# A change to a kernel

A Trainium2 kernel in raw Bass. Each change is traced through the code before it is run; then its result is given, and at the end why.

## The inputs

From the reference program:

~~~python
kernel_name = 'mk_prb_d1_jaxref_r8_1b6516'
~~~

The reference program's inputs, by name, type and shape:

~~~text
L0_attn_hidden_states: float32 [8, 256, 256]
L0_attn_W_in: float32 [256, 8512]
L0_attn_conv_w: float32 [4352, 4]
L0_attn_conv_b: float32 [4352]
L0_attn_A: float32 [64]
L0_attn_D: float32 [64]
L0_attn_dt_bias: float32 [64]
L0_attn_norm_w: float32 [4096]
L0_attn_W_out: float32 [4096, 256]
L0_ffn_W1: float32 [6, 1024, 256]
L0_ffn_B1: float32 [6, 1024]
L0_ffn_W2: float32 [6, 256, 1024]
L0_ffn_B2: float32 [6, 256]
L0_ffn_LN_G: float32 [5, 256]
L0_ffn_LN_B: float32 [5, 256]
~~~

## The kernel

This version passes the check below. Parts that the changes do not touch are left out, as marked.

~~~python
from collections import namedtuple
from contextlib import ExitStack
import concourse.bass as bass
from concourse import mybir
F32 = mybir.dt.float32
F32R = mybir.dt.float32r
ALU = mybir.AluOpType
ACT = mybir.ActivationFunctionType
P = 128
SEQ = 256
NSEQ = 8
TOK = NSEQ * SEQ
TILES = TOK // P
DM = 256
KD = DM // P
DI = 4096
NCT = DI // P
PAIRS = NCT // 2
HD = 64
HPT = P // HD
NH = DI // HD
TAPS = 4
BLK = 512
NB = TOK // BLK
TPB = BLK // P
SPB = BLK // SEQ
LW = SEQ + P
HID = 1024
KH = HID // P
NL = 6
EPS = 1e-5
TINY = 1.2e-38
CAP = 80.0
BG_BLOCK = NB - 1
HB = 4
LAG = 2
SPLITS = 3
# ... lines 38 to 46 stand in the diff
    scratch = lambda name, shape, dt=F32: nc.dram_tensor(name, shape, dt, kind="Internal").ap()
    dram = Scratch(cs=scratch("cs_rows", [NH, TOK]), xn=scratch("xn_rows", [TOK, DM]),
                   xs=scratch("xn_split", [2, P, KD, TOK]),
                   wsplit=scratch("w_split", [NCT, P, 2, 2 * KD * P]),
                   osplit=scratch("o_split", [PAIRS, P, 2, 2 * DM]),
                   decs=scratch("dec_units", [NCT, P, SPB * HPT * LW]),
                   fin=scratch("ffn_rows", [TOK, DM]))
    tiled = lambda ap: ap.rearrange("(t p) d -> p t d", p=P)
    with ExitStack() as ctx:
        def sb(name, shape, dt=F32):
            return ctx.enter_context(nc.sbuf_tensor(name, shape, dt))
        ident = sb("ident", [P, P])
        xhi = sb("xhi", [P, KD, TOK], F32R)
        xlo = sb("xlo", [P, KD, TOK], F32R)
        gmat = sb("gmat", [P, NSEQ, LW])
        tokpar = sb("tokpar", [P, TILES, NH])
# ... lines 63 to 81 stand in the diff
        sb = lambda name, shape, dt=F32: ctx.enter_context(nc.sbuf_tensor("prep_" + name, shape, dt))
        sem = lambda name: ctx.enter_context(nc.semaphore("prep_" + name))
        hid = sb("hid", [P, TILES, DM])
        stats = sb("stats", [P, TILES, 6])
        mv = sb("mv", [P, TILES, 2])
        vare = sb("vare", [P, TILES])
        rstd = sb("rstd", [P, TILES])
        mhalf = sb("mhalf", [P, TPB])
# ... lines 90 to 102 left out
        wraw = sb("wraw", [P, 2 * KD * P])
        whi = sb("whi", [P, 2 * KD, P], F32R)
        wlo = sb("wlo", [P, 2 * KD, P], F32R)
        conv = sb("conv", [P, TAPS + 1])
        w1tiles = first.raw[:, 0:KD * HID].rearrange("p (k m) -> p k m", k=KD)
# ... lines 108 to 124 left out
        hi_done = sem("hi_done")
# ... lines 126 to 135 left out
        u_done = sem("u_done")
# ... lines 137 to 151 left out
        tr_done = sem("tr_done")
        tr_copied = sem("tr_copied")
        tokpar_done = sem("tokpar_done")
        block = ctx.enter_context(nc.Block())
        @block.sync
        def _(sp):
            for b in range(NB):
                sp.dma_start(hid[:, b * TPB:(b + 1) * TPB, :],
                             tiled(hidden)[:, b * TPB:(b + 1) * TPB, :]).then_inc(hid_in[b], 16)
                if b == 0:
                    sp.dma_start(ident[:], ident_in).then_inc(const_in, 16)
                if b == 1:
                    sp.dma_start(bc_raw, w_bcdt).then_inc(bc_in, 16)
            for dst, src in ((par, dt_par), (cbc, conv_bc), (mask, mask_in)):
# ... lines 166 to 172 stand in the diff
                             hid[:, b * TPB:(b + 1) * TPB, :]).then_inc(xn_out, 16)
            sp.wait_ge(cs_done, NSEQ)
            sp.dma_start(dram.cs, dtcs[HD:P, :]).then_inc(cs_out, 16)
            sp.wait_ge(xn_out, 16 * NB)
            sp.wait_ge(cs_out, 16)
        @block.gpsimd
        def _(pool):
            pool.memset(mhalf[:], -0.5).then_inc(mhalf_set, 1)
            pool.memset(tiny[:], TINY).then_inc(tiny_set, 1)
            pool.wait_ge(mhalf_set, 1)
            for b in range(NB):
                pool.wait_ge(vare_done, b + 1)
                pool.tensor_tensor(rstd[:, b * TPB:(b + 1) * TPB], vare[:, b * TPB:(b + 1) * TPB],
                                   mhalf[:], ALU.pow).then_inc(rstd_done, 1)
                if b == 1:
                    pool.wait_ge(bc_hi_done, 1)
                    pool.tensor_tensor(bc_lo[:], bc_raw, bc_hi[:].bitcast(F32),
                                       ALU.subtract).then_inc(bc_split, 1)
            pool.wait_ge(w_hi_done, 1)
            pool.tensor_tensor(wlo[:].rearrange("p k m -> p (k m)"), wraw[:],
                               whi[:].rearrange("p k m -> p (k m)").bitcast(F32),
                               ALU.subtract).then_inc(w_lo_done, 1)
            pool.memset(ones[:], 1.0).then_inc(ones_set, 1)
            for b in range(NB):
                c = slice(b * BLK, (b + 1) * BLK)
                pool.wait_ge(ln_done, b + 1)
                pool.tensor_tensor(u[:, c], w[:, c], u[:, c], ALU.subtract).then_inc(log_done, 1)
                pool.wait_ge(log_done, b + 1)
                pool.wait_ge(v_done, b + 1)
                pool.tensor_tensor(u[:, c], v[:, c], u[:, c], ALU.add
                                   ).then_inc(softplus_done, 1)
            for j in range(KH):
                pool.wait_ge(first.hi_done, j + 1)
                hj = slice(j * P, (j + 1) * P)
                pool.tensor_tensor(first.lo[:, :, hj], w1tiles[:, :, hj],
                                   first.hi[:, :, hj].bitcast(F32),
                                   ALU.subtract).then_inc(first.split, 1)
            for b in range(NB):
                t = slice(b * TPB, (b + 1) * TPB)
                pool.wait_ge(tr_copied, b + 1)
                pool.tensor_tensor(tokpar[:, t, :], tokraw[:, t, 0:NH], tokraw[:, t, NH:],
                                   ALU.add).then_inc(tokpar_done, 1)
        @block.tensor
        def _(pe):
# ... lines 217 to 280 left out
        def _(act):
            def conv0(n):
                m, b = n // NB, n % NB
                act.wait_ge(proj_done, NB + n + 1)
                act.activation(bct[:, m, b * BLK:(b + 1) * BLK], bank[(NB + n) % 8][:], ACT.Identity,
                               bias=cbc[:, m, TAPS:TAPS + 1],
                               scale=cbc[:, m, TAPS - 1:TAPS]).then_inc(conv0_done, 1)
            for b in range(NB):
                if b == 1:
                    act.wait_ge(bc_in, 16)
                    act.copy(bc_hi[:], bc_raw).then_inc(bc_hi_done, 1)
                for k in range(KD):
                    act.wait_ge(xt_done, KD * b + k + 1)
# ... lines 294 to 300 stand in the diff
                c = slice(b * BLK, (b + 1) * BLK)
                act.wait_ge(proj_done, b + 1)
                act.activation(u[:, c], bank[b][:], ACT.Abs, bias=par[:, 0:1]).then_inc(abs_done, 1)
                act.activation(v[:, c], bank[b][:], ACT.Relu, bias=par[:, 0:1]).then_inc(v_done, 1)
                for j in (2 * b, 2 * b + 1):
                    hj = slice(j * P, (j + 1) * P)
                    act.copy(first.hi[:, :, hj], w1tiles[:, :, hj]).then_inc(first.hi_done, 1)
# ... lines 308 to 331 left out
            for b in range(NB):
                c = slice(b * BLK, (b + 1) * BLK)
                act.wait_ge(softplus_done, b + 1)
                act.activation(dtcs[0:HD, c], u[0:HD, c], ACT.Ln,
                               bias=tiny[0:HD, :]).then_inc(logdt_done, 1)
# ... lines 337 to 351 left out
        def _(dve):
# ... lines 353 to 439 left out
def project(pe, dst, w_hi, w_lo, xhi, xlo, b):
    cols = slice(b * BLK, (b + 1) * BLK)
# ... lines 442 to 445 left out
def load_rows(sp, cs_dram, srow, srow_in, c, b):
    for h in range(HPT):
        sp.dma_start(srow[:, b, h, :],
                     cs_dram[HPT * c + h:HPT * c + h + 1, b * BLK:(b + 1) * BLK]
                     .partition_broadcast(P)).then_inc(srow_in[b], 16)
def conv_tap(dve, dst, src, weight, k):
    d = dst.rearrange("p (s t) -> p s t", t=SEQ)
    s = src.rearrange("p (s t) -> p s t", t=SEQ)
    return dve.scalar_tensor_tensor(d[:, :, k:SEQ], s[:, :, 0:SEQ - k], weight, d[:, :, k:SEQ],
                                    ALU.mult, ALU.add)
def wait_past(eng, sem, count):
# ... lines 457 to 494 stand in the diff
        srow_in = [sem(f"srow_in{i}") for i in range(NB - 1)]
# ... lines 496 to 505 left out
        floor_set = sem("floor_set")
# ... lines 507 to 517 left out
        o_added = sem("o_added")
# ... lines 519 to 537 stand in the diff
                sp.dma_start(wlo[:, e].rearrange("p k m -> p (k m)").bitcast(F32), dram.wsplit[c][:, 1]).then_inc(w_in[e], 16)
            def load_o(q):
                e = q % 2
                sp.dma_start(ohi[:, e].rearrange("p e d -> p (e d)").bitcast(F32), dram.osplit[q][:, 0]).then_inc(o_in[e], 16)
                sp.dma_start(olo[:, e].rearrange("p e d -> p (e d)").bitcast(F32), dram.osplit[q][:, 1]).then_inc(o_in[e], 16)
# ... lines 543 to 557 stand in the diff
                if c + 1 < NCT:
                    for b in range(COMPUTED):
                        sp.wait_ge(dec_done, SPB * (COMPUTED * c + b + 1))
                        load_rows(sp, dram.cs, srow, srow_in, c + 1, b)
                        if b == 1 and 1 <= c < NCT - 2:
                            sp.wait_ge(conv_done, NB * (c + 1))
                            sp.dma_start(conv[:, c % 2], conv_par[c + 2]).then_inc(conv_in[c % 2], 16)
                            sp.wait_ge(pz_done, NB * (c + 1))
                            load_w(c + 2)
# ... lines 567 to 572 stand in the diff
                if c % 2 and c >= 5:
# ... lines 574 to 576 left out
            sp.dma_start(fin, tiled(dram.fin)).then_inc(fin_in, 16)
            for b in range(NB):
                sp.wait_ge(out_rows, TPB * (b + 1))
# ... lines 580 to 587 stand in the diff
                if not 0 <= c < NCT:
# ... lines 589 to 591 left out
                pool.tensor_tensor(glo[:, t.par, cols(b)], yg[:, b, :],
# ... lines 593 to 609 left out
            def step(c):
# ... lines 611 to 624 left out
            steps(step)
            pool.wait_ge(pool_set, 2)
            for half in range(2):
# ... lines 628 to 639 stand in the diff
                    pe.wait_ge(conv_done, NB * t.c + b - 1)
                else:
                    wait_past(pe, z_done, NB * t.c + b - 1)
                project(pe, pa[b % 2], whi[:, t.par, 0:KD], wlo[:, t.par, 0:KD], xhi, xlo,
# ... lines 644 to 665 left out
            def outputs(c, b, s):
# ... lines 667 to 678 left out
                for j, i, m in ((0, slice(o, o + SEQ), slice(0, SEQ)),
                                (1, slice(o + P, o + SEQ), slice(SEQ, LW))):
                    for h in range(HPT):
                        hp = slice(h * HD, (h + 1) * HD)
                        last = pe.matmul(py[b % 2][hp, i], xtok[:, b % 2, 2 * s + j, hp],
                                         ring(c, b)[:, s, h, m], start=(j == 0), stop=(j == 1))
                last.then_inc(y_done, 1)
            def output_rows(c, k):
# ... lines 687 to 692 stand in the diff
                wait_past(pe, o_added, 2 * NB * q + 2 * b + i - 1)
                for t in (2 * i, 2 * i + 1):
                    dst = po[i][:, (t % 2) * DM:(t % 2 + 1) * DM]
                    r = slice((b * TPB + t) * P, (b * TPB + t + 1) * P)
# ... lines 697 to 712 left out
            def step(c):
# ... lines 714 to 737 left out
                output_rows(c - 1, 0)
# ... lines 739 to 747 stand in the diff
                t = tile_of(c)
# ... lines 749 to 753 left out
                act.activation(xt[t.par][:, cols(b)], pa[b % 2], ACT.Identity,
                               bias=conv[:, t.par, TAPS:TAPS + 1],
                               scale=conv[:, t.par, TAPS - 1:TAPS]).then_inc(conv0_done, 1)
# ... lines 757 to 770 left out
            def decays(c, b, s):
# ... lines 772 to 782 left out
                for h in range(HPT):
                    act.activation(ring(c, b)[:, s, h, P:SEQ], srow[:, b, h, i1:i1 + P], ACT.Exp,
                                   bias=tokpar[:, tile, HPT * c + h:HPT * c + h + 1], scale=-1.0)
                d = ring(c, b)[:, s].rearrange("p h (k i) -> p h k i", i=P)[:, :, 0:3:2, :]
                act.activation(d, d, ACT.Exp, scale=-1.0).then_inc(dec_done, 1)
            def square(c, b):
# ... lines 789 to 793 left out
                if c == 0:
                    act.activation(sqacc[:, cols(b)], yg[:, b, :], ACT.Square).then_inc(sq_done, 1)
# ... lines 796 to 798 left out
            def copy_tokens(c, b):
                if not 0 <= c < NCT:
# ... lines 801 to 806 stand in the diff
                         ).then_inc(xtok_copied, 1)
            def high(c, b):
# ... lines 809 to 813 left out
                act.copy(ghi[:, t.par, cols(b)], yg[:, b, :]).then_inc(ghi_done, 1)
            def step(c):
# ... lines 816 to 842 left out
                silu_x(c + 1, 1)
# ... lines 844 to 851 stand in the diff
                t = tile_of(c)
                before, done = [(conv0_done, tap1_done), (tap1_done, tap2_done),
                                (tap2_done, conv_done)][k - 1]
# ... lines 855 to 867 stand in the diff
                for h in range(HPT):
                    first = SEQ if s == 0 else P
                    for j, i, k in ((0, slice(i0, i0 + first), slice(0, first)),
                                    (1, slice(i0 + P, i0 + SEQ), slice(SEQ, LW))):
# ... lines 872 to 898 left out
            def add_rows(c, k):
# ... lines 900 to 902 left out
                m = 2 * NB * q + 2 * b + i
# ... lines 904 to 909 stand in the diff
                    dve.tensor_tensor(rows, po[i][:], rows, ALU.add).then_inc(o_added, 1)
            def mean_squares(half):
                t = slice(half * TILES // 2, (half + 1) * TILES // 2)
                dve.wait_ge(ms_done, half + 1)
                dve.tensor_scalar(meansq[:, t], pt[:, t], 1.0 / DI, EPS, ALU.mult,
                                  ALU.add).then_inc(ms_copied, 1)
# ... lines 916 to 922 left out
            def step(c):
# ... lines 924 to 952 left out
                taps(c + 2, 1, 3)
# ... lines 954 to 987 stand in the diff
        p3 = ps("p3")
        floor = ps("floor")
        rows2 = [p2[t // 2][:, t % 2 * DM:(t % 2 + 1) * DM] for t in range(TPB)]
# ... lines 991 to 997 stand in the diff
        w2_split = sem("w2_split")
        grow_in = sem("grow_in")
        brow_done = sem("brow_done")
        first_done = sem("first_done")
        gelu_done = sem("gelu_done")
# ... lines 1003 to 1025 stand in the diff
        oraw_in = sem("bg_oraw_in")
        scaled_o = sem("bg_scaled_o")
        bhi_done = sem("bg_hi_done")
        blo_done = sem("bg_lo_done")
        split_out = [sem(f"bg_split_out{i}") for i in range(SPLITS)]
        bg_arg_done = sem("bg_arg_done")
# ... lines 1032 to 1041 stand in the diff
            n, j = max(m, 0) // KH, m % KH
            i = table.get((n % NB, j)) if m >= 0 else None
# ... lines 1044 to 1054 left out
        def before(l, b):
            if b == 0:
                return (l - 1, NB - 1) if l else None
            return (l, b - 1) if l < NL - 1 else None
# ... lines 1059 to 1066 stand in the diff
                             ).then_inc(split_out[n % SPLITS], 16)
                sp.dma_start(shape(dst[:, 1]), low.bitcast(F32)).then_inc(split_out[n % SPLITS], 16)
            def stored(n):
                sp.wait_ge(split_out[n % SPLITS], 32 * (n // SPLITS + 1))
            def load_w(c):
                sp.dma_start(wraw[:, c % SPLITS], w_xz[c]).then_inc(wraw_in[c % SPLITS], 16)
            def load_o(q):
                sp.dma_start(oraw[:], w_out[q]).then_inc(oraw_in, 16)
# ... lines 1075 to 1081 left out
            sp.dma_start(grow[:, 2, :], b2[0:1, :].partition_broadcast(P)).then_inc(grow_in, 16)
            sp.dma_start(res[:], tiled(dram.xn)).then_inc(res_in, 16)
            load_srow(1)
            sp.dma_start(gbc[:], ln_cols).then_inc(const_in, 16)
# ... lines 1086 to 1088 left out
            load_o(0)
# ... lines 1090 to 1096 stand in the diff
                                             b2[l + 1:l + 2, :])):
                        sp.dma_start(grow[:, i, :], row.partition_broadcast(P)).then_inc(grow_in, 16)
                    sp.dma_start(w2raw[:], w2[l + 1]).then_inc(w2_in, 16)
                if l == 0 and j == 3:
                    cols = slice(b * BLK, (b + 1) * BLK)
# ... lines 1102 to 1130 left out
                for s in range(SPB):
                    for k in units(m, s + 3):
                        sp.wait_ge(bg_g_done, SPB * k + s + 1)
                        sp.dma_start(dram.decs[k][:, s * HPT * LW:(s + 1) * HPT * LW],
                                     unit[:, k % 2, s].rearrange("p h i -> p (h i)")
                                     ).then_inc(unit_out[k % 2][s], 16)
            slots(step)
            for s in range(SPB):
                sp.wait_ge(unit_out[0][s], 8 * NCT)
# ... lines 1140 to 1158 stand in the diff
                pool.tensor_tensor(w1lo[:, :, hj], w1tiles[:, :, hj], w1hi[:, :, hj].bitcast(F32),
                                   ALU.subtract).then_inc(w1_split, 1)
            def w2_lo(l, j):
                pool.wait_ge(w2_hi_done, KH * l + j + 1)
# ... lines 1163 to 1194 left out
            def step(m, l, b, j):
# ... lines 1196 to 1219 left out
                if l == NL - 1 and (b, j) in HIDDEN_SLOTS:
                    i = HIDDEN_SLOTS.index((b, j))
                    r = res[:, i * TPB:(i + 1) * TPB, :]
                    pool.wait_ge(hid_in[i % 2], 16 * (i // 2 + 1))
# ... lines 1224 to 1231 stand in the diff
                    pe.wait_ge(w1_split, KH * l + j + 1)
                if j == 0 and l:
                    pe.wait_ge(xlo_done, KD * (n - NB + 1))
                wait_past(pe, hlo_done, KH * n + j - HB + 1)
                hj = slice(j * P, (j + 1) * P)
                project(pe, p1[j % HB][:], w1hi[:, :, hj], w1lo[:, :, hj], xhi, xlo,
                        b).then_inc(first_done, 1)
            def transposes(l, b, k):
                n = NB * l + b
                if k == 0:
                    pe.wait_ge(norm_done, TPB * (n + 1))
                wait_past(pe, xlo_done, KD * n + k)
                for t in range(TPB):
                    last = pe.transpose(p3[:, t * P:(t + 1) * P],
                                        u[:, b % 2, t, k * P:(k + 1) * P], ident[:])
                last.then_inc(tr_done, 1)
            def second_product(l, b, j):
                n = NB * l + b
                if b == 0:
                    pe.wait_ge(w2_split, KH * l + j + 1)
                pe.wait_ge(hlo_done, KH * n + j + 1)
                for t in range(TPB):
                    if j == 0 and t % 2 == 0:
                        wait_past(pe, u_done, TPB * (n - 1) + t + 2)
                    dst = rows2[t]
                    k = slice(t * P, (t + 1) * P)
                    pe.matmul(dst, hhi[:, j, k], w2hi[:, j, :], start=(j == 0 and t % 2 == 0), stop=False)
                    pe.matmul(dst, hhi[:, j, k], w2lo[:, j, :], start=False, stop=False)
# ... lines 1260 to 1268 stand in the diff
                elif l < NL - 1:
# ... lines 1270 to 1278 stand in the diff
                act.wait_ge(first_done, m + 1)
                act.activation(p1[j % HB][:], p1[j % HB][:], ACT.Gelu,
                               bias=b1c[:, j:j + 1]).then_inc(gelu_done, 1)
                act.wait_ge(gelu_done, m + 1)
                wait_past(act, second_done, m - KH + 1)
                act.copy(hhi[:, j, :], p1[j % HB][:]).then_inc(hhi_done, 1)
            def x_hi(l, b, k):
# ... lines 1286 to 1289 left out
                act.copy(xhi[:, k, b * BLK:(b + 1) * BLK], p3[:]).then_inc(xhi_done, 1)
            def w1_hi(l, j):
                hj = slice(j * P, (j + 1) * P)
                act.copy(w1hi[:, :, hj], w1tiles[:, :, hj]).then_inc(w1_hi_done, 1)
# ... lines 1294 to 1300 stand in the diff
                act.wait_ge(wraw_in[k % SPLITS], 16 * ((k - 1) // SPLITS + 1))
                wait_past(act, split_out[n % SPLITS], 32 * (n // SPLITS))
                act.copy(bhi[:, n % SPLITS], wraw[:, k % SPLITS]).then_inc(bhi_done, 1)
            def split_o(k):
                n, q = splits(k), k // 2
                act.wait_ge(oraw_in, 16 * (q + 1))
                for e in range(2):
                    act.activation(oraw[:, e, 0:DM], oraw[:, e, 0:DM], ACT.Identity,
                                   scale=oraw[:, e, DM:DM + 1]).then_inc(scaled_o, 1)
# ... lines 1310 to 1313 left out
            def decays(k):
                act.wait_ge(bg_arg_done, SPB * (k + 1))
# ... lines 1316 to 1319 left out
            for j in range(KH):
                hidden_tile(0, 0, j)
                w2_hi(0, j)
# ... lines 1323 to 1329 stand in the diff
                    biases(l + 1)
                if b < NB - 1:
# ... lines 1332 to 1336 left out
                if b == 3 and not last:
                    act.wait_ge(second_done, KH * (NB * l + b) + j + 1)
# ... lines 1339 to 1345 left out
                    if k % 2:
                        split_o(k)
# ... lines 1348 to 1355 stand in the diff
                dve.tensor_tensor(hlo[:, j, :], p1[j % HB][:], hhi[:, j, :].bitcast(F32),
                                  ALU.subtract).then_inc(hlo_done, 1)
            def sums(l, b):
                n = NB * l + b
                dve.wait_ge(res_done, n + 1)
                if n >= 2:
                    dve.wait_ge(tr_done, KD * (n - 1))
                    dve.wait_ge(res_done, NB + n - 1)
# ... lines 1364 to 1383 left out
            def x_full(l, b, k):
# ... lines 1385 to 1387 left out
                dve.wait_ge(tr_done, KD * n + k + 1)
                col = 2 * KD * l + k
                dve.tensor_scalar(p3[:], p3[:], gbc[:, col:col + 1],
                                  gbc[:, col + KD:col + KD + 1], ALU.mult,
                                  ALU.add).then_inc(xf_done, 1)
            def x_lo(l, b, k):
                n = NB * l + b
                dve.wait_ge(xhi_done, KD * n + k + 1)
# ... lines 1396 to 1408 stand in the diff
                wait_past(dve, unit_out[k % 2][s], 16 * (k // 2))
                for hd in range(HPT):
                    i0 = s * SEQ
                    for jt, i, seg in ((0, slice(i0, i0 + SEQ), slice(0, SEQ)),
                                       (1, slice(i0 + P, i0 + SEQ), slice(SEQ, LW))):
# ... lines 1414 to 1420 left out
            dve.memset(floor[:, 0:1], -CAP).then_inc(floor_set, 1)
            dve.wait_ge(floor_set, 1)
            for j in range(KH - LAG):
                h_lo(j)
            def step(m, l, b, j):
                last = l == NL - 1
                prior = before(l, b)
                if j == 0:
# ... lines 1429 to 1435 stand in the diff
                    x_lo(*older(l, b), 1)
                if prior and j == 1:
                    normalised(*prior)
                if m + KH - LAG < NL * NB * KH:
# ... lines 1440 to 1444 left out
                for s in range(SPB):
# ... lines 1446 to 1452 stand in the diff
    from concourse.bass_utils import run_bass_kernel_spmd
    a = {k: np.asarray(v) for k, v in inputs.items()}
    def cols(x, n):
# ... lines 1456 to 1459 left out
    conv = np.concatenate([a["L0_attn_conv_w"], a["L0_attn_conv_b"][:, None]], axis=1)
    conv = conv.reshape(NCT + 2, P, TAPS + 1)
    w1 = a["L0_ffn_W1"].transpose(0, 2, 1).reshape(NL, KD, P, HID).transpose(0, 2, 1, 3)
# ... lines 1463 to 1465 left out
    ln_cols = np.stack([a["L0_ffn_LN_G"].reshape(NL - 1, KD, P), a["L0_ffn_LN_B"].reshape(NL - 1, KD, P)],
                       axis=1)
    arrays = dict(
        hidden=a["L0_attn_hidden_states"].reshape(TOK, DM),
        w_bcdt=np.concatenate([dt, dt, bc], axis=2),
        w_xz=xz.transpose(2, 0, 1, 3).reshape(NCT, P, 2 * KD * P),
        conv_par=conv[:NCT],
        d_par=np.repeat(a["L0_attn_D"], HD).reshape(NCT, P, 1),
        conv_bc=np.moveaxis(conv[NCT:], 0, 1),
        dt_par=np.stack([np.tile(a["L0_attn_dt_bias"], 2), np.tile(a["L0_attn_A"], 2)], axis=1),
        w_out=np.concatenate([a["L0_attn_W_out"], a["L0_attn_norm_w"][:, None]], axis=1)
        .reshape(NCT // 2, 2, P, DM + 1).transpose(0, 2, 1, 3),
        w1=np.concatenate([w1.reshape(NL, P, KD * HID), b1], axis=2),
        w2=a["L0_ffn_W2"].transpose(0, 2, 1).reshape(NL, KH, P, DM).transpose(0, 2, 1, 3),
        b2=a["L0_ffn_B2"],
        ln_g=a["L0_ffn_LN_G"],
        ln_b=a["L0_ffn_LN_B"],
        ln_cols=np.moveaxis(ln_cols, 3, 0).reshape(P, -1),
# ... lines 1484 to 1495 left out
~~~

## The check

Each version is built for the chip and then run in the instruction-level simulator with its race detector on. The run must end, and the outputs must be finite and agree with the reference within bounds. A version can fail by a data race, a semaphore race, a deadlock, NaN or inf, wrong values, a read of memory that it has not written, or a refusal by the build. The simulator fills memory that was never written with NaN and refuses most reads of bytes that still belong to an earlier tile.

## Change 1, to the kernel above

~~~diff
--- before.py
+++ after.py
@@ -38,9 +38,13 @@
 WEIGHT_SLOTS = {(0, 2): 0, (0, 6): 1, (1, 2): 2, (1, 6): 3, (2, 2): 4, (3, 2): 5}
 UNIT_SLOTS = {(0, 2): 0, (0, 4): 1, (1, 2): 2, (1, 4): 3, (2, 3): 4, (3, 3): 5}
 TILES_PER_LAYER = 6
+SLOTS = NL * NB * KH
 HIDDEN_SLOTS = [(0, 3), (0, 5), (1, 1), (1, 4)]
 Scratch = namedtuple("Scratch", "cs xn xs wsplit osplit decs fin")
-W1 = namedtuple("W1", "raw hi lo loaded hi_done split")
+W1 = namedtuple("W1", "raw hi lo bias loaded hi_done split")
+Handover = namedtuple("Handover", "rows_read rows_stored x_back scaled transposed hidden_added res_done units_stored")
+Programs = namedtuple("Programs", "sync gpsimd tensor scalar vector last_rows back rows_out")
+Small = namedtuple("Small", "meansq mhalf rms onesq")
 Stages = namedtuple("Stages", "px_done pz_done conv0_done tap1_done tap2_done conv_done x_done z_done")
 def build(nc, hidden, w_bcdt, conv_bc, dt_par, w_xz, conv_par, d_par, w_out,
           w1, w2, b2, ln_g, ln_b, ln_cols, ident_in, mask_in, out):
@@ -63,19 +67,49 @@
         xt0 = sb("xt0", [P, TOK])
         zt0 = sb("zt0", [P, TOK])
         stages = Stages(*[ctx.enter_context(nc.semaphore(name)) for name in Stages._fields])
+        conv = sb("mix_conv", [P, 2, TAPS + 1])
+        dcol = sb("mix_dcol", [P, 2, 1])
+        small = Small(meansq=sb("mix_meansq", [P, TILES]), mhalf=sb("mix_mhalf", [P, TILES]),
+                      rms=sb("mix_rms", [P, TILES]), onesq=sb("mix_onesq", [P, 2]))
+        b1raw = sb("b1raw", [P, KH])
+        sem = lambda name: ctx.enter_context(nc.semaphore(name))
         with ExitStack() as early:
-            w1raw = early.enter_context(nc.sbuf_tensor("w1raw", [P, KD * HID + KH], F32))
+            w1raw = early.enter_context(nc.sbuf_tensor("w1raw", [P, KD * HID], F32))
             w1hi = early.enter_context(nc.sbuf_tensor("w1hi", [P, KD, HID], F32R))
             w1lo = early.enter_context(nc.sbuf_tensor("w1lo", [P, KD, HID], F32R))
-            w1_in = early.enter_context(nc.semaphore("w1_in"))
-            w1_hi_done = early.enter_context(nc.semaphore("w1_hi_done"))
-            w1_split = early.enter_context(nc.semaphore("w1_split"))
-            first = W1(w1raw, w1hi, w1lo, w1_in, w1_hi_done, w1_split)
+            first = W1(w1raw, w1hi, w1lo, b1raw, sem("w1_in"), sem("w1_hi_done"), sem("w1_split"))
             prepare(nc, hidden, dram, w_bcdt, conv_bc, dt_par, mask_in, ident_in, ident,
                     xhi, xlo, gmat, tokpar, w_xz, conv_par, xt0, zt0, stages, w1, first, tiled)
-            mlp(nc, hidden, dram, w1, w2, b2, ln_g, ln_b, ln_cols, w_xz, w_out, ident, xhi, xlo,
-                gmat, tokpar, first, tiled)
-        mix(nc, dram, conv_par, d_par, ident, xhi, xlo, gmat, tokpar, xt0, zt0, stages, out, tiled)
+            handover = Handover(*[sem(f"handover_{name}") for name in Handover._fields])
+            feed = mlp(nc, ctx, hidden, dram, w1, w2, b2, ln_g, ln_b, ln_cols, w_xz, w_out, ident, xhi, xlo,
+                       gmat, tokpar, first, tiled, handover)
+        mixer = mix(nc, ctx, dram, conv_par, d_par, ident, xhi, xlo, gmat, tokpar, xt0, zt0, stages, out, tiled,
+                    conv, dcol, small, handover, feed)
+        block = ctx.enter_context(nc.Block())
+        @block.sync
+        def _(sp):
+            feed.sync(sp)
+            mixer.sync(sp)
+        @block.gpsimd
+        def _(pool):
+            feed.gpsimd(pool)
+            mixer.gpsimd(pool)
+        @block.tensor
+        def _(pe):
+            feed.tensor(pe, 0, SLOTS - 2)
+            mixer.tensor(pe, -2, 2)
+            feed.tensor(pe, SLOTS - 2, SLOTS)
+            mixer.tensor(pe, 2, NCT + 5)
+        @block.scalar
+        def _(act):
+            feed.scalar(act)
+            mixer.scalar(act)
+        @block.vector
+        def _(dve):
+            feed.vector(dve)
+            mixer.vector(dve, -2, 0)
+            feed.last_rows(dve)
+            mixer.vector(dve, 0, NCT + 5)
 def prepare(nc, hidden, dram, w_bcdt, conv_bc, dt_par, mask_in, ident_in, ident,
             xhi, xlo, gmat, tokpar, w_xz, conv_par, xt0, zt0, stages, w1, first, tiled):
     with ExitStack() as ctx:
@@ -166,7 +200,8 @@
                 sp.dma_start(dst[:], src).then_inc(consts_in, 16)
             sp.dma_start(wraw[:], w_xz[0]).then_inc(w_in, 16)
             sp.dma_start(conv[:], conv_par[0]).then_inc(conv_in, 16)
-            sp.dma_start(first.raw[:], w1[0]).then_inc(first.loaded, 16)
+            sp.dma_start(first.raw[:], w1[0][:, 0:KD * HID]).then_inc(first.loaded, 16)
+            sp.dma_start(first.bias[:], w1[0][:, KD * HID:]).then_inc(first.loaded, 16)
             for b in range(NB):
                 sp.wait_ge(xn_done, TPB * (b + 1))
                 sp.dma_start(tiled(dram.xn)[:, b * TPB:(b + 1) * TPB, :],
@@ -294,7 +329,7 @@
                     act.copy(xhi[:, k, b * BLK:(b + 1) * BLK], tp[b % 2][k][:]).then_inc(hi_done, 1)
             act.wait_ge(w_in, 16)
             act.copy(whi[:].rearrange("p k m -> p (k m)"), wraw[:]).then_inc(w_hi_done, 1)
-            act.wait_ge(first.loaded, 16)
+            act.wait_ge(first.loaded, 32)
             act.wait_ge(consts_in, 48)
             act.wait_ge(tiny_set, 1)
             for b in range(NB):
@@ -457,38 +492,35 @@
     if not (isinstance(count, int) and count <= 0):
         eng.wait_ge(sem, count)
 Tile = namedtuple('Tile', 'c par pair')
-def mix(nc, dram, conv_par, d_par, ident, xhi, xlo, gmat, tokpar, xt0, zt0, stages, out, tiled):
-    with ExitStack() as ctx:
+def mix(nc, outer, dram, conv_par, d_par, ident, xhi, xlo, gmat, tokpar, xt0, zt0, stages, out, tiled,
+        conv, dcol, small, handover, feed):
+    ctx = outer
+    if True:
         sb = lambda name, shape, dt=F32: ctx.enter_context(nc.sbuf_tensor("mix_" + name, shape, dt))
         ps = lambda name: ctx.enter_context(nc.psum_tensor("mix_" + name, [P, BLK], F32))
-        sem = lambda name: ctx.enter_context(nc.semaphore("mix_" + name))
-        dcol = sb("dcol", [P, 2, 1])
+        sem = lambda name: outer.enter_context(nc.semaphore("mix_" + name))
+        meansq, mhalf, rms, onesq = small
         whi = sb("whi", [P, 2, 2 * KD, P], F32R)
         wlo = sb("wlo", [P, 2, 2 * KD, P], F32R)
-        conv = sb("conv", [P, 2, TAPS + 1])
-        srow = sb("srow", [P, NB - 1, HPT, BLK])
         xt = [xt0, sb("xt1", [P, TOK])]
         zt = [zt0, sb("zt1", [P, TOK])]
         acc = sb("acc", [P, TILES, DM])
-        meansq = sb("meansq", [P, TILES])
-        mhalf = sb("mhalf", [P, TILES])
-        rms = sb("rms", [P, TILES])
         ohi = sb("ohi", [P, 2, 2, DM], F32R)
         olo = sb("olo", [P, 2, 2, DM], F32R)
-        xtok = sb("xtok", [P, 2, TPB, P])
-        dec = sb("dec", [P, NB, SPB, HPT, LW])
         yg = sb("yg", [P, NB, BLK])
+        sqacc = sb("sqacc", [P, TOK])
         ghi = sb("ghi", [P, 2, TOK], F32R)
         glo = sb("glo", [P, 2, TOK], F32R)
+        srow = sb("srow", [P, NB - 1, HPT, BLK])
+        dec = sb("dec", [P, NB, SPB, HPT, LW])
+        xtok = sb("xtok", [P, 2, TPB, P])
         sq = sb("sq", [P, 2, BLK])
-        sqacc = sb("sqacc", [P, TOK])
-        onesq = sb("onesq", [P, 2])
         pab = ctx.enter_context(nc.psum_tensor("mix_pab", [P, 2 * BLK], F32))
         pa = [pab[:, i * BLK:(i + 1) * BLK] for i in range(2)]
+        py = [ps(f"py{i}") for i in range(2)]
+        po = [ps(f"po{i}") for i in range(2)]
         pt = ps("pt")
         floor = ps("floor")
-        py = [ps(f"py{i}") for i in range(2)]
-        po = [ps(f"po{i}") for i in range(2)]
         fin = xhi[:].bitcast(F32).rearrange("p k t -> p (k t)").rearrange("p (t d) -> p t d", t=TILES)
         w_in = [sem(f"w_in{i}") for i in range(2)]
         conv_in = [sem(f"conv_in{i}") for i in range(2)]
@@ -519,19 +551,17 @@
         pool_set = sem("pool_set")
         ms_done = sem("ms_done")
         ms_copied = sem("ms_copied")
-        block = ctx.enter_context(nc.Block())
         def tile_of(c):
             return Tile(c, c % 2, c // 2)
         COMPUTED = NB - 1
         def ring(c, b):
             return dec[:, b]
-        def steps(step):
-            for c in range(-2, NCT + 5):
+        def steps(step, start=-2, stop=NCT + 5):
+            for c in range(start, stop):
                 step(c)
         def cols(b):
             return slice(b * BLK, (b + 1) * BLK)
-        @block.sync
-        def _(sp):
+        def sync(sp):
             def load_w(c):
                 e = c % 2
                 sp.dma_start(whi[:, e].rearrange("p k m -> p (k m)").bitcast(F32), dram.wsplit[c][:, 0]).then_inc(w_in[e], 16)
@@ -543,15 +573,25 @@
             def load_units(c):
                 sp.dma_start(dec[:, BG_BLOCK].rearrange("p s h i -> p (s h i)"), dram.decs[c]
                              ).then_inc(units_in, 16)
-            load_rows(sp, dram.cs, srow, srow_in, 0, 0)
             load_w(1)
             sp.dma_start(conv[:, 1], conv_par[1]).then_inc(conv_in[1], 16)
             sp.dma_start(dcol[:, 0], d_par[0]).then_inc(d_in[0], 16)
-            load_rows(sp, dram.cs, srow, srow_in, 0, 1)
-            load_rows(sp, dram.cs, srow, srow_in, 0, 2)
-            load_units(0)
+            for b in range(COMPUTED):
+                load_rows(sp, dram.cs, srow, srow_in, 0, b)
             load_w(2)
             sp.dma_start(conv[:, 0], conv_par[2]).then_inc(conv_in[0], 16)
+            feed.back(sp, 0)
+            feed.back(sp, 1)
+            sp.wait_ge(handover.scaled, NB * (NL - 1))
+            sp.wait_ge(handover.res_done, NB * NL)
+            sp.wait_ge(handover.transposed, KD * NB * (NL - 1))
+            load_units(0)
+            feed.rows_out(sp, 0)
+            feed.back(sp, 2)
+            feed.rows_out(sp, 1)
+            feed.back(sp, 3)
+            feed.rows_out(sp, 2)
+            sp.wait_ge(handover.hidden_added, NB)
             load_o(0)
             load_o(1)
             for c in range(NCT):
@@ -567,6 +607,8 @@
                 if c:
                     sp.wait_ge(y_done, SPB * NB * c)
                     load_units(c)
+                if c == 0:
+                    feed.rows_out(sp, NB - 1)
                 if c + 1 < NCT:
                     wait_past(sp, yd_done, NB * c)
                     sp.dma_start(dcol[:, (c + 1) % 2], d_par[c + 1]).then_inc(d_in[(c + 1) % 2], 16)
@@ -580,8 +622,7 @@
                 sp.dma_start(tiled(out)[:, b * TPB:(b + 1) * TPB, :],
                              acc[:, b * TPB:(b + 1) * TPB, :]).then_inc(out_done, 16)
             sp.wait_ge(out_done, 16 * NB)
-        @block.gpsimd
-        def _(pool):
+        def gpsimd(pool):
             pool.memset(onesq[:], 1.0).then_inc(pool_set, 1)
             pool.memset(mhalf[:], -0.5).then_inc(pool_set, 1)
             def low(c, b):
@@ -628,12 +669,13 @@
                 t = slice(half * TILES // 2, (half + 1) * TILES // 2)
                 pool.wait_ge(ms_copied, half + 1)
                 pool.tensor_tensor(rms[:, t], meansq[:, t], mhalf[:, t], ALU.pow).then_inc(rms_done, 1)
-        @block.tensor
-        def _(pe):
+        def tensor(pe, start, stop):
             def project_x(c, b):
                 if not 1 <= c < NCT:
                     return
                 t = tile_of(c)
+                if c == 1 and b == 0:
+                    pe.wait_ge(handover.x_back, 32 * NB)
                 if b == 0:
                     pe.wait_ge(w_in[t.par], 32 * ((t.c + 1) // 2))
                 if b >= 2:
@@ -687,6 +729,8 @@
                 if not 2 <= c < NCT + 2:
                     return
                 q, b, i = c // 2 - 1, 2 * (c % 2) + k // 2, k % 2
+                if q == 0 and b == 0:
+                    pe.wait_ge(handover.rows_read, TPB * NB * NL)
                 if i == 0:
                     pe.wait_ge(glo_done, NB * (2 * q + 1) + b + 1)
                     pe.wait_ge(o_in[q % 2], 32 * (q // 2 + 1))
@@ -739,9 +783,8 @@
                 output_rows(c - 1, 1)
                 if c - 1 == NCT + 1:
                     mean_squares(1)
-            steps(step)
-        @block.scalar
-        def _(act):
+            steps(step, start, stop)
+        def scalar(act):
             def conv0(c, b):
                 if not 1 <= c < NCT:
                     return
@@ -801,6 +844,8 @@
                     return
                 t = tile_of(c)
                 n = NB * t.c + b
+                if n == 0:
+                    act.wait_ge(handover.res_done, NB * NL)
                 act.wait_ge(xtok_done, n + 1)
                 wait_past(act, y_done, SPB * (n - 1))
                 act.copy(xtok[:, b % 2].rearrange("p t c -> p (t c)"), pt[:]
@@ -844,8 +889,7 @@
                 silu_z(c + 1, 2)
                 silu_x(c + 1, 2)
             steps(step)
-        @block.vector
-        def _(dve):
+        def vector(dve, start, stop):
             def taps(c, i, k):
                 if not 1 <= c < NCT:
                     return
@@ -855,13 +899,15 @@
                 dve.wait_ge(before, NB * c + 2 * i + 2)
                 conv_tap(dve, xt[t.par][:, 2 * i * BLK:2 * (i + 1) * BLK], pab[:],
                          conv[:, t.par, TAPS - 1 - k:TAPS - k], k).then_inc(done, 2)
-            dve.memset(floor[:, 0:1], -CAP).then_inc(floor_set, 1)
-            dve.wait_ge(floor_set, 1)
             def exponents(c, b, s):
                 if not 0 <= c < NCT:
                     return
                 t = tile_of(c)
                 i0 = s * SEQ
+                if c == 0 and b == 0 and s == 0:
+                    dve.wait_ge(handover.units_stored, 1)
+                    dve.wait_ge(handover.res_done, NB * NL)
+                    dve.wait_ge(handover.transposed, KD * NB * (NL - 1))
                 if s == 0:
                     dve.wait_ge(srow_in[b], 16 * HPT * (t.c + 1))
                 wait_past(dve, y_done, SPB * (NB * (t.c - 1) + b) + s + 1)
@@ -904,6 +950,8 @@
                 dve.wait_ge(o_done, m + 1)
                 wait_past(dve, o_added, m - 2 * NB + 1)
                 rows = acc[:, b * TPB + 2 * i:b * TPB + 2 * i + 2, :].rearrange("p t d -> p (t d)")
+                if m == 0:
+                    dve.wait_ge(handover.rows_stored, 16 * NB)
                 if q == 0:
                     dve.tensor_copy(rows, po[i][:]).then_inc(o_added, 1)
                 else:
@@ -954,34 +1002,35 @@
                 add_dx(c + 1, 1)
                 gate(c + 1, 1)
                 exponents(c + 2, 0, 1)
-            steps(step)
-def mlp(nc, hidden, dram, w1, w2, b2, ln_g, ln_b, ln_cols, w_xz, w_out, ident, xhi, xlo,
-        gmat, tokpar, first, tiled):
+            steps(step, start, stop)
+        return Programs(sync, gpsimd, tensor, scalar, vector, None, None, None)
+def mlp(nc, outer, hidden, dram, w1, w2, b2, ln_g, ln_b, ln_cols, w_xz, w_out, ident, xhi, xlo,
+        gmat, tokpar, first, tiled, handover):
     with ExitStack() as ctx:
         sb = lambda name, shape, dt=F32: ctx.enter_context(nc.sbuf_tensor("mlp_" + name, shape, dt))
         ps = lambda name: ctx.enter_context(nc.psum_tensor("mlp_" + name, [P, BLK], F32))
-        sem = lambda name: ctx.enter_context(nc.semaphore("mlp_" + name))
-        w1raw, w1hi, w1lo, w1_in, w1_hi_done, w1_split = first
+        sem = lambda name: outer.enter_context(nc.semaphore("mlp_" + name))
+        w1raw, w1hi, w1lo, b1raw, w1_in, w1_hi_done, w1_split = first
         res = sb("res", [P, TILES, DM])
         w2raw = sb("w2raw", [P, KH, DM])
         w2hi = sb("w2hi", [P, KH, DM], F32R)
         w2lo = sb("w2lo", [P, KH, DM], F32R)
+        hhi = sb("hhi", [P, KH, BLK], F32R)
+        hlo = sb("hlo", [P, KH, BLK], F32R)
+        unit = sb("unit", [P, 2, SPB, HPT, LW])
+        srow = sb("srow", [P, 2, HPT, BLK])
+        wraw = sb("wraw", [P, SPLITS, 2 * KD * P])
+        bhi = sb("bhi", [P, SPLITS, 2 * KD * P], F32R)
+        u = sb("u2", [P, 2, TPB, DM])
+        grow = sb("grow", [P, 3, DM])
+        oraw = sb("oraw", [P, 2, DM + 1])
         b1c = sb("b1c", [P, KH])
         gbc = sb("gbc", [P, (NL - 1) * 2 * KD])
-        grow = sb("grow", [P, 3, DM])
-        hhi = sb("hhi", [P, KH, BLK], F32R)
-        hlo = sb("hlo", [P, KH, BLK], F32R)
-        u = sb("u2", [P, 2, TPB, DM])
         stats = sb("stats2", [P, TPB, 6])
         mv = sb("mv2", [P, TPB, 2])
         vare = sb("vare2", [P, TPB])
         rstd = sb("rstd2", [P, TPB])
         mhalf = sb("mhalf2", [P, TPB])
-        srow = sb("srow", [P, 2, HPT, BLK])
-        unit = sb("unit", [P, 2, SPB, HPT, LW])
-        wraw = sb("wraw", [P, SPLITS, 2 * KD * P])
-        oraw = sb("oraw", [P, 2, DM + 1])
-        bhi = sb("bhi", [P, SPLITS, 2 * KD * P], F32R)
         hidt = [w2raw[:, i * TPB:(i + 1) * TPB, :] for i in range(2)]
         p1 = [ps(f"p1{i}") for i in range(HB)]
         p2 = [ps(f"p2{i}") for i in range(2)]
@@ -991,7 +1040,7 @@
         const_in = sem("const_in2")
         res_in = sem("res_in")
         x_saved = [sem(f"x_saved{b}") for b in range(NB)]
-        x_back = sem("x_back")
+        x_back = handover.x_back
         w2_in = sem("w2_in")
         b1_done = sem("b1_done")
         w2_hi_done = sem("w2_hi_done")
@@ -1003,23 +1052,23 @@
         hhi_done = sem("hhi_done")
         hlo_done = sem("hlo_done")
         second_done = sem("second_done")
-        u_done = sem("u_done2")
+        u_done = handover.rows_read
         stats_done = sem("stats_done2")
         stats_seen = sem("stats_seen")
         mv_done = sem("mv_done2")
         vare_done = sem("vare_done2")
         rstd_done = sem("rstd_done2")
         norm_done = sem("norm_done2")
-        tr_done = sem("tr_done2")
+        tr_done = handover.transposed
         xf_done = sem("xf_done")
         xhi_done = sem("xhi_done")
         xlo_done = sem("xlo_done")
-        scaled_done = sem("scaled_done")
-        res_done = sem("res_done")
+        scaled_done = handover.scaled
+        res_done = handover.res_done
         pool_set = sem("pool_set2")
         hid_in = [sem(f"hid_in2{i}") for i in range(2)]
-        all_added = sem("all_added")
-        fin_out = sem("fin_out")
+        all_added = handover.hidden_added
+        fin_out = handover.rows_stored
         floor_set = sem("floor_set2")
         srow_in = [sem(f"bg_srow_in{i}") for i in range(2)]
         wraw_in = [sem(f"bg_wraw_in{i}") for i in range(SPLITS)]
@@ -1032,10 +1081,9 @@
         bg_dec_done = sem("bg_dec_done")
         bg_g_done = sem("bg_g_done")
         unit_out = [[sem(f"bg_unit_out{e}{i}") for i in range(SPB)] for e in range(2)]
-        block = ctx.enter_context(nc.Block())
-        w1tiles = w1raw[:, 0:KD * HID].rearrange("p (k m) -> p k m", k=KD)
-        def slots(step):
-            for m in range(NL * NB * KH):
+        w1tiles = w1raw[:].rearrange("p (k m) -> p k m", k=KD)
+        def slots(step, start=0, stop=SLOTS):
+            for m in range(start, stop):
                 n, j = m // KH, m % KH
                 step(m, n // NB, n % NB, j)
         def at(table, m):
@@ -1059,8 +1107,7 @@
         def older(l, b):
             n = NB * l + b - 2
             return divmod(n, NB) if 0 <= n < NB * (NL - 1) else None
-        @block.sync
-        def _(sp):
+        def sync(sp):
             def store_split(n, dst, low, shape):
                 sp.wait_ge(blo_done, n + 1)
                 sp.dma_start(shape(dst[:, 0]), shape(bhi[:, n % SPLITS].bitcast(F32))
@@ -1090,7 +1137,9 @@
             def step(m, l, b, j):
                 if l < NL - 1 and b == 0 and j == 0:
                     sp.wait_ge(w2_split, KH * l + KH)
-                    sp.dma_start(w1raw[:], w1[l + 1]).then_inc(w1_in, 16)
+                    sp.dma_start(w1raw[:], w1[l + 1][:, 0:KD * HID]).then_inc(w1_in, 16)
+                    sp.wait_ge(b1_done, l + 1)
+                    sp.dma_start(b1raw[:], w1[l + 1][:, KD * HID:]).then_inc(w1_in, 16)
                 if l < NL - 1 and b == 0 and j == 2:
                     sp.wait_ge(res_done, NB * (l + 1))
                     for i, row in enumerate((ln_g[l:l + 1, :], ln_b[l:l + 1, :],
@@ -1140,19 +1189,18 @@
                 sp.wait_ge(unit_out[1][s], 8 * NCT)
             for i in range(SPLITS):
                 sp.wait_ge(split_out[i], 32 * ((NCT - 1 + PAIRS + SPLITS - 1 - i) // SPLITS))
-            for b in range(NB):
-                cols = slice(b * BLK, (b + 1) * BLK)
-                sp.wait_ge(first_done, KH * (NB * (NL - 1) + b + 1))
-                for i, half in enumerate((xhi, xlo)):
-                    sp.dma_start(half[:, :, cols].bitcast(F32), dram.xs[i][:, :, cols]).then_inc(x_back, 16)
-            for b in range(NB):
-                sp.wait_ge(u_done, TPB * (NB * (NL - 1) + b + 1))
-                sp.dma_start(tiled(dram.fin)[:, b * TPB:(b + 1) * TPB, :],
-                             res[:, b * TPB:(b + 1) * TPB, :]).then_inc(fin_out, 16)
-            sp.wait_ge(x_back, 32 * NB)
-            sp.wait_ge(fin_out, 16 * NB)
-        @block.gpsimd
-        def _(pool):
+            sp.wait_ge(w1_split, KH * NL)
+            sp.sem_inc(handover.units_stored, 1)
+        def back(sp, b):
+            cols = slice(b * BLK, (b + 1) * BLK)
+            sp.wait_ge(first_done, KH * (NB * (NL - 1) + b + 1))
+            for i, half in enumerate((xhi, xlo)):
+                sp.dma_start(half[:, :, cols].bitcast(F32), dram.xs[i][:, :, cols]).then_inc(x_back, 16)
+        def rows_out(sp, b):
+            sp.wait_ge(u_done, TPB * (NB * (NL - 1) + b + 1))
+            sp.dma_start(tiled(dram.fin)[:, b * TPB:(b + 1) * TPB, :],
+                         res[:, b * TPB:(b + 1) * TPB, :]).then_inc(fin_out, 16)
+        def gpsimd(pool):
             def w1_lo(l, j):
                 pool.wait_ge(w1_hi_done, KH * l + j + 1)
                 hj = slice(j * P, (j + 1) * P)
@@ -1224,8 +1272,7 @@
                     pool.wait_ge(res_done, NB * NL)
                     pool.tensor_tensor(r, r, hidt[i % 2], ALU.add).then_inc(all_added, 1)
             slots(step)
-        @block.tensor
-        def _(pe):
+        def tensor(pe, start, stop):
             def first_product(l, b, j):
                 n = NB * l + b
                 if b == 0 and l:
@@ -1260,9 +1307,10 @@
                     last = pe.matmul(dst, hlo[:, j, k], w2hi[:, j, :], start=False,
                                      stop=(j == KH - 1 and t % 2 == 1))
                 last.then_inc(second_done, 1)
-            for j in range(KH):
-                first_product(0, 0, j)
             def step(m, l, b, j):
+                if m == 0:
+                    for i in range(KH):
+                        first_product(0, 0, i)
                 second_product(l, b, j)
                 if b < NB - 1:
                     first_product(l, b + 1, j)
@@ -1270,9 +1318,8 @@
                     first_product(l + 1, 0, j)
                 if j in (2, 5) and before(l, b):
                     transposes(*before(l, b), (j - 2) // 3)
-            slots(step)
-        @block.scalar
-        def _(act):
+            slots(step, start, stop)
+        def scalar(act):
             def hidden_tile(l, b, j):
                 n = NB * l + b
                 m = KH * n + j
@@ -1294,7 +1341,7 @@
             def w2_hi(l, j):
                 act.copy(w2hi[:, j, :], w2raw[:, j, :]).then_inc(w2_hi_done, 1)
             def biases(l):
-                act.copy(b1c[:], w1raw[:, KD * HID:]).then_inc(b1_done, 1)
+                act.copy(b1c[:], b1raw[:]).then_inc(b1_done, 1)
                 act.wait_ge(b1_done, l + 1)
             def split_w(k):
                 n = splits(k) - 1
@@ -1323,7 +1370,7 @@
             def step(m, l, b, j):
                 last = l == NL - 1
                 if j == 0 and b == 2 and not last:
-                    act.wait_ge(w1_in, 16 * (l + 2))
+                    act.wait_ge(w1_in, 32 * (l + 2))
                 if j == 0 and b == 3 and not last:
                     act.wait_ge(w2_in, 16 * (l + 2))
                     act.wait_ge(gelu_done, KH * NB * (l + 1))
@@ -1348,8 +1395,14 @@
                 for k in units(m, 1):
                     decays(k)
             slots(step)
-        @block.vector
-        def _(dve):
+        def last_sums(dve, b):
+            n = NB * (NL - 1) + b
+            dve.wait_ge(all_added, b + 1)
+            dve.wait_ge(second_done, KH * (n + 1))
+            for t in range(TPB):
+                r = res[:, b * TPB + t, :]
+                dve.tensor_tensor(r, rows2[t], r, ALU.add).then_inc(u_done, 1)
+        def vector(dve):
             def h_lo(m):
                 j = m % KH
                 dve.wait_ge(hhi_done, m + 1)
@@ -1396,13 +1449,6 @@
                 dve.tensor_tensor(xlo[:, k, b * BLK:(b + 1) * BLK], p3[:],
                                   xhi[:, k, b * BLK:(b + 1) * BLK].bitcast(F32),
                                   ALU.subtract).then_inc(xlo_done, 1)
-            def last_sums(b):
-                n = NB * (NL - 1) + b
-                dve.wait_ge(all_added, b + 1)
-                dve.wait_ge(second_done, KH * (n + 1))
-                for t in range(TPB):
-                    r = res[:, b * TPB + t, :]
-                    dve.tensor_tensor(r, rows2[t], r, ALU.add).then_inc(u_done, 1)
             def exponents(k, s):
                 if s == 0:
                     dve.wait_ge(srow_in[k % 2], 16 * HPT * (k // 2 + 1))
@@ -1429,7 +1475,7 @@
                     if prior:
                         sums(*prior)
                     elif last:
-                        last_sums(b - 1)
+                        last_sums(dve, b - 1)
                 if prior and j == 0:
                     variances(*prior)
                 if older(l, b) and j == 0:
@@ -1446,7 +1492,9 @@
                     for k in units(m, 0):
                         exponents(k, s)
             slots(step)
-            last_sums(NB - 1)
+        def last_rows(dve):
+            last_sums(dve, NB - 1)
+        return Programs(sync, gpsimd, tensor, scalar, vector, last_rows, back, rows_out)
 def kernel(**inputs):
     import numpy as np
     import concourse.bacc as bacc
~~~

### Trace

1. The diff, in order.
- `build`: conv, dcol, small tensors and `b1raw` move outside; one Block now runs feed and mixer. PE runs feed 0..189, mixer -2..1, feed 190..191, then the rest. DVE runs feed, mixer -2..-1, `last_rows`, then the rest.
- prepare: W1 load split in two, wait 16 becomes 32.
- mix: buffers and banks reordered, Block removed, `back`/`rows_out` calls added, handover waits added, floor memset removed.
- mlp: buffers reordered, semaphores kept in outer, bias load split, tail DMAs moved into helpers, `units_stored` added, PE prologue moved to m == 0.

2. Layout, in KiB from the start of `early`. Feed: w1raw 0-8, w1hi 8-16, w1lo 16-24, res 24-40, w2raw 40-48, w2hi 48-56, w2lo 56-64, hhi 64-80, hlo 80-96, unit 96-108, srow 108-116, wraw 116-122, bhi 122-128, u 128-136, grow 136-139, oraw from 139. Mixer: whi/wlo 0-8, xt1 8-16, zt1 16-24, acc 24-40, ohi/olo 40-48, yg 48-56, sqacc 56-64, ghi 64-80, glo 80-96, srow 96-108, dec 108-132, xtok 132-136, sq 136-140. Each overlay needs an order.

3. Space in bytes. Persistent: 512 + 16384·2 + 12288 + 4096 + 8192·2 = 66048. New small ones: 40+8+64+64+64+8+32 = 280. Feed: 144392 to the end of oraw, then 32+80+96+32+16+16+16 = 288. The total is 211008, against about 212,800 (the Trainium skill's SBUF page gives about 208 KiB usable). It fits by about 1,700.

4. Bias load. `first.loaded` receives 16+16, and waits become 32 and `32 * (l + 2)`: at l=0 this is 64 = 32+32; at l=4 it is 192. Could b1raw be overwritten before its copy? `sp.wait_ge(b1_done, l + 1)` follows the copy of layer l. `biases(l+1)` runs at b=3, after the b=2 wait. Closed.

5. First mixer loads. `load_w(1)` writes over w1raw. `sp.wait_ge(w1_split, KH * NL)` is 48, six layers of eight, and each Pool split follows ACT's read. DRAM weights are covered by split_out waits. srow overlays unit: unit_out reaches 8·32 = 256 = 16 units at 16. Both precede the loads. Only afterwards is units_stored incremented.

6. Activation reload. `back(b)` waits first_done 168, 176, 184, 192; the last comes from slot (5,2,7), number 183, inside feed 0..189. `rows_out` 0..2 wait for 84, 88, 92, met by DVE at (5,1,0), (5,2,0), (5,3,0). PE waits x_back 128 = 8 DMAs of 16. No cycle arises here.

7. Units. `load_units(0)` fills dec block 3 at 126-132, over bhi and u slot 0. Stores of bhi are awaited; scaled 20, res_done 24, transposed 40 cover the u users. Pool's existing hidden-add wait also uses `NB * NL`, so 24 is attainable. DVE's dec blocks 0..2 at 108-126 cover feed srow, wraw and bhi; DVE waits units_stored first. xtok is written after `res_done` and after PE's xtok_done, which follows PE's u transposes.

8. PSUM. Feed: p1 banks 0-3, p2 4-5, p3 6, floor 7. Mixer: pab 0-1, py 2-3, po 4-5, pt 6, floor 7. PE writes pab after second_product j=5, where it waited hlo_done 190; banks 0 and 1 last held j=4 and j=5, so both are read out. py covers j=6 and j=7, read by ACT and DVE in feed. Outputs need decays, from ACT after its feed; those need DVE arguments, after `h_lo`. The skill's PSUM page states both queues are strict FIFO. po waits rows_read 96 = 4·24, after `last_rows`.

9. The floor memset is gone. Who writes bank 7, column 0? `dve.memset(floor[:, 0:1], -CAP)` in feed, followed by its wait, on the same bank. Both allocation lists give eight banks with floor last. The value is the same CAP and nothing printed overwrites it.

10. PE slots 190 and 191 still read w2hi, w2lo, hhi and hlo for j=6,7 while mixer steps have begun. w2hi j=6,7 is 54-56, precisely yg b=3; w2lo j=6,7 is sqacc b=3. DVE before `last_rows` ends with step -1: the visible calls are `add_dx(0, 1)` and `gate(0, 1)`, touching yg at 50-52, that is j=2,3. Those follow y_done, and PE issued j ≤ 5 before. hhi/hlo j=6,7 is ghi/glo parity 1, b=2,3: channel 1, gated from DVE step 0 on. `last_rows` waits second_done 192, which closes the later blocks.

11. Does PE step 1 wait on DVE step 0, stuck behind `last_rows`? DVE by step -1 has done `taps(1,1,3)` and `exponents(1,0,1)`. PE's step body is partly omitted; the printed part works on c-1 (`output_rows(c - 1, 0)`), inactive until c=3. The printed lines do not show a need for later DVE work, but this lag cannot be fully confirmed. If outputs also use c-1, step 1 needs channel 0 only, whose arguments are ready.

12. acc overlays res. DVE at m == 0 waits rows_stored 64. `rows_out(3)` is issued by SP at c == 0 after dec_done of channel 0, and waits 96 from `last_rows`, which does not depend on add_rows. No cycle. ohi overlays w2raw; hidden_added 4 closes Pool's hidt reads. Writes of xt1/zt1 follow PE projections, issued after first_product 191.

13. Removed `fin_out` wait on SP: `dram.fin` is read back at the end. DVE passed rows_stored at m=0 and SP's later y_done waits descend through DVE's later exponents, so the stores are ordered.

14. No printed line fails. The riskiest access is yg/sqacc over w2hi/w2lo while PE still has two slots; the split at SLOTS-2 and `last_rows` before DVE step 0 closes it. The residual risk is a deadlock in PE's omitted step order. A pass is forecast.

Verdict before the run: it passes the check (chance of passing: 74 in 100).

### Result

The version read memory that it had not written, or went out of bounds.

~~~text
RuntimeError: Attempt to read data for psum tensor mix_floor (id: 23) accessed memory that's potentially conflicting with
  - mlp_floor (line 1011, 
~~~

## Trying a fix

The message refuses a read through `mix_floor` of bytes last held by `mlp_floor`; it is cut inside the second tensor's entry. Line 1011 belongs to `mlp_floor`: it is the `ps = lambda` of `mlp`. Both lists end with `floor` in bank 7. The change deleted the mixer's memset and its wait, so only the feed's memset supplies column 0. An equal `-CAP` at the same address does not initialise the other tensor, which step 9 assumed. The read is likely in the left-out rest of `exponents`, first reached at channel 0, block 0, s = 0. The repair can write column 0 through `mix_floor`; that write must come after the feed's reads and before that call reads it. Placing it behind the three handover waits of `exponents` does both. No other printed mixer tensor lost its own write.

~~~diff
--- before.py
+++ after.py
@@ -909,4 +909,6 @@
                     dve.wait_ge(handover.res_done, NB * NL)
                     dve.wait_ge(handover.transposed, KD * NB * (NL - 1))
+                    dve.memset(floor[:, 0:1], -CAP).then_inc(floor_set, 1)
+                    dve.wait_ge(floor_set, 1)
                 if s == 0:
                     dve.wait_ge(srow_in[b], 16 * HPT * (t.c + 1))
~~~

The memset writes the column under the mixer's name once, and `floor_set` reaches 1 before the read. `units_stored` follows the stores of every background unit, so the feed's floor reads are finished; `last_rows` uses banks 4 and 5. No space or semaphore is added. The fault stopped the run at an early mixer access, so a race or a deadlock between PE steps -2 to 1, `last_rows` and the left-out calls may still show. That is the main risk. Chance of passing: 77 in 100.

The patched version passed the check.

The pass confirms that writing column 0 under the mixer's name ends the refusal, and it shows none of the feared deadlock or race; the patched version was not run on a chip. The patch ends the refusal by restoring a removed initialisation; the stored value stays the same, so it only quiets the check. It gives up only the removal of that memset. That `exponents` holds the first read was inferred; the line that reads `floor` is among the left-out lines. Creating one `floor` in `build` for both phases, after `prepare`, which indexes eight banks of its own, should also serve; that was not run.

## Why change 1 failed

The deciding rule is the check's own: the simulator refuses most reads of bytes that still belong to an earlier tile, this one included, even when the value is right. Before change 1, the mixer's own memset of `floor`, with its wait on `floor_set`, stood ahead of all mixer work on VectorE and met this rule.

On a chip (not run) the column would likely still hold -CAP: the PSUM page says nothing resets data within a process, and no printed line overwrites that bank. Only the checker objects.

The trace in hindsight. Step 9 went wrong. It noticed that "The floor memset is gone", asked who writes the column, and closed on equal bank and equal value. It assumed that bytes written through one tensor may be read through another at the same address. The conclusion of step 14, "No printed line fails", and its forecast of a pass rested on this and were wrong too.

The printed code showed otherwise before the run: `mix` creates its own `floor = ps("floor")` with the prefix `"mix_"`, while `mlp` creates another with `"mlp_"`, and the rule about earlier tiles is printed under the check. Step 9's finding that both floors share the last bank was right. Together with the missing memset it was exactly the condition for the refusal.

The space total of 211008 bytes recounts correctly. Step 14 named `yg` and `sqacc` as the riskiest access, and a deadlock in PE's step order as the residual risk. The patched version changed neither place and passed.

To carry over. When a change removes an initialisation because an earlier phase left the same value at the same address, check that the bytes are written under the new tensor's name before its first read; the simulator judges ownership, not value.
